# A change to a kernel

A Trainium2 kernel in raw Bass. Each change is traced through the code before it is run; then its result is given, and at the end why.

## The inputs

The reference program's inputs, by name, type and shape:

~~~text
x: float32 [8, 1024, 128]
adj: float32 [8, 1024, 1024]
nodemask: int32 [8, 1024]
L0_gnn_W_w: float32 [128, 128]
L0_gnn_W_b: float32 [128]
L0_gnn_a_w: float32 [256]
L0_gnn_a_b: float32 []
L1_gnn_Wr1: float32 [128, 128]
L1_gnn_Wx1: float32 [128, 128]
L1_gnn_b1: float32 [128]
L1_gnn_g1: float32 [128]
L1_gnn_be1: float32 [128]
L1_gnn_Wr2: float32 [128, 128]
L1_gnn_Wx2: float32 [128, 128]
L1_gnn_b2: float32 [128]
L1_gnn_g2: float32 [128]
L1_gnn_be2: float32 [128]
L1_gnn_Wr3: float32 [128, 128]
L1_gnn_Wx3: float32 [128, 128]
L1_gnn_b3: float32 [128]
L1_gnn_g3: float32 [128]
L1_gnn_be3: float32 [128]
L1_gnn_Wl: float32 [384, 128]
L1_gnn_bl: float32 [128]
L2_gnn_weight: float32 [128, 128]
L2_gnn_bias: float32 [128]
L3_gnn_U: float32 [128, 128]
~~~

## The kernel

This version passes the check below. Parts that the changes do not touch are left out, as marked.

~~~python
import itertools
from contextlib import ExitStack
import concourse.bass as bass
from concourse import mybir
ALU = mybir.AluOpType
ACT = mybir.ActivationFunctionType
F32 = mybir.dt.float32
BF16 = mybir.dt.bfloat16
F16 = mybir.dt.float16
I32 = mybir.dt.int32
F8 = mybir.dt.float8e5
U16 = mybir.dt.uint16
AX = mybir.AxisListType.X
P = 128
HALF = 512
# ... lines 16 to 27 left out
        self.B, self.N, self.D = x.shape
        self.NB = self.N // P
        self.T = self.B * self.NB
        self.NH = self.N // HALF
        self.HB = HALF // P
# ... lines 33 to 49 left out
def along_features(col, d):
    return col.unsqueeze(2).to_broadcast([P, col.shape[1], d])
# ... lines 52 to 63 left out
        last = v.bn_aggr(w["pair"][:, t, :], w["part"][:, t, :])
# ... lines 65 to 76 left out
def norm_apply(nc, act, x, out, w, b, done):
    s = w["stat"]
    act.wait_ge(w["scale_ready"], b + 1)
    act.sem_inc(w["passed"], 1)
    for t in range(s.shape[2]):
        last = nc.scalar.activation(out[:, t, :], x(t), ACT.Relu, bias=s[:, 2, t:t + 1], scale=s[:, 1, t:t + 1])
    last.then_inc(done, 1)
# ... lines 84 to 95 left out
    def sb(self, name, shape, dt):
        return self.stack.enter_context(self.nc.sbuf_tensor(f"{self.tag}_{name}", shape, dt))
    def ps(self, name, shape, dt=F32):
        return self.stack.enter_context(self.nc.psum_tensor(f"{self.tag}_{name}", shape, dt))
    def sem(self, name):
        self.sems.append(self.nc.alloc_semaphore(f"{self.tag}_{name}"))
        return self.sems[-1]
# ... lines 103 to 117 left out
def attention_phase(nc, z, A, K):
    B, N, NB, D, T = z.B, z.N, z.NB, z.D, z.T
    W, PITCH = D + 2, D + 8
    CB = 2
    NC = NB // CB
    NA = 3
    order = [(i + 1) % B for i in range(B)]
    with Scope(nc, "att") as s:
        adjT = [s.sb("adjT0", [P, NB, N], F32), K["keepadj"]]
# ... lines 127 to 150 left out
        acc = [s.ps(f"acc{i}", [P, 2, 2, 256]) for i in range(NA)]
# ... lines 152 to 158 left out
        h_ready, score_ready, exp_ready, rhs_ready = (s.sem(n) for n in ("h_ready", "score_ready", "exp_ready", "rhs_ready"))
        sums_ready, sums_done, adj_used, bits_ready, columns_ready = (s.sem(n) for n in (
            "sums_ready", "sums_done", "adj_used", "bits_ready", "columns_ready"))
# ... lines 162 to 166 left out
        with nc.Block() as block:
# ... lines 168 to 319 left out
            def _(dve):
# ... lines 321 to 330 left out
                def score_sums(i):
                    dve.wait_ge(h_ready, i + 1)
# ... lines 333 to 339 left out
                def bits(i, c):
                    dve.wait_ge(chunk_loaded[i % 2][c], 16 * (i // 2 + 1))
                    sl = slice(c * CB, (c + 1) * CB)
                    v.tensor_scalar(K["T8"][:, order[i], sl, :], adjT[i % 2][:, sl, :], 0.0, None, ALU.is_gt, saturate=False).then_inc(bits_ready, 1)
                def finish(i, k):
                    n = i * 2 + k
                    a = acc[n % NA]
                    tile = order[i] * NB + 4 * k
                    dve.wait_ge(sums_ready, n + 1)
                    v.tensor_copy(K["rowsum"][:, tile:tile + 4].rearrange("p (k e) -> p k e", e=2), a[:, :, :, D + 1])
                    gk = G[i % 2][:, 4 * k:4 * k + 4].rearrange("p (k e) -> p k e", e=2)
                    v.tensor_tensor(q4[:, 0], a[:, :, :, D], gk, ALU.mult)
                    dve.drain()
                    v.reciprocal(q4[:, 1], q4[:, 0])
                    dve.drain()
                    v.tensor_tensor(q4[:, 2], q4[:, 1], gk, ALU.mult)
                    dve.drain()
                    for e in range(4):
                        xs = K["X"][:, tile + e, :]
                        last = v.scalar_tensor_tensor(xs, a[:, e // 2, e % 2, 0:D], q4[:, 2, e // 2, e % 2:e % 2 + 1], xs,
                                                      ALU.mult, ALU.add)
                    dve.drain().then_inc(sums_done, 1)
# ... lines 362 to 364 left out
                last.then_inc(abc_ready, 1)
# ... lines 366 to 404 left out
def removal_phase(nc, z, A, K):
    B, N, NB = z.B, z.N, z.NB
# ... lines 407 to 414 left out
    with Scope(nc, "rem") as s:
        cand = [s.sb(f"cand{i}", [P, B, 2 * P], F16) for i in range(2)]
        final = [s.sb(f"final{i}", [P, B, 2 * P], BF16) for i in range(2)]
        entry = [s.sb(f"entry{i}", [P, B, 2 * P], BF16) for i in range(2)]
# ... lines 419 to 448 left out
        with nc.Block() as block:
# ... lines 450 to 460 left out
            def _(pe):
# ... lines 462 to 470 left out
                def codes(nb, c):
# ... lines 472 to 483 left out
                    mm.then_inc(ring_ready, 1)
# ... lines 485 to 492 left out
                def far_codes(nb, graphs):
                    n0, f0 = nb * P, (nb + 1) * P
                    for b in graphs:
# ... lines 496 to 503 left out
                        if f0 < N:
                            mm.then_inc(ring_ready, 1)
                def current(nb, graphs):
                    for b in graphs:
# ... lines 508 to 513 left out
                        mm.then_inc(ring_ready, 1)
# ... lines 515 to 519 left out
                def lost(nb, spans, par, hits, n, done):
# ... lines 521 to 533 left out
                    mm.then_inc(done, 1)
# ... lines 535 to 538 left out
                for nb in range(NB):
# ... lines 540 to 565 left out
                    add(pk[0:1, 2, :], K["ones16"][:, 0:1], moved[:]).then_inc(flag_sum, 1)
# ... lines 567 to 578 left out
            def _(act):
# ... lines 580 to 586 left out
                def codes(nb, c):
                    o = take()
                    a.activation(cand[nb % 2][:, 4 * c:4 * c + 4, 0:wide(nb)], o[:].rearrange("p (e k) -> p e k", e=4)[:, :, 0:wide(nb)],
                                 ACT.Identity, bias=minus4096[:, 0:1]).then_inc(cand_ready, 1)
                    act.drain().then_inc(ring_free, 1)
                def distances(nb, graphs):
                    act.wait_ge(far_params, nb + 1)
                    for b in graphs:
# ... lines 595 to 598 left out
                        bias = shift[nb % 2][:, b:b + 1]
# ... lines 600 to 605 left out
                def current(nb, graphs):
                    for b in graphs:
# ... lines 608 to 610 left out
                        act.sem_inc(cur_ready, 1)
# ... lines 612 to 635 left out
            def _(dve):
# ... lines 637 to 666 left out
                def hits(nb, k, done):
                    for b in range(B):
                        last = v.tensor_scalar(hit[:, b, 0:k], cand[nb % 2][:, b, 0:k], 1.0, c1[:, b:b + 1], ALU.add, ALU.is_equal)
                        if b % 4 == 3:
                            last.then_inc(done, 1)
# ... lines 672 to 755 left out
def fuse_phase(nc, z, A, K, scratch):
    B, N, NB, NH, HB, D = z.B, z.N, z.NB, z.NH, z.HB, z.D
# ... lines 758 to 760 left out
    NR, NM = 2, 2
    NC, CB = NB // 2, 2
    NP, NW = len(pieces), NB * NH
    ZW, AW = D + 1, 170
    T8 = K["T8"]
    adjT = K["adj"]
    with Scope(nc, "fuse") as s:
# ... lines 768 to 770 left out
        hT = s.sb("hT", [P, N], F32)
# ... lines 772 to 781 left out
        acc = s.ps("acc", [P, 3, HALF])
# ... lines 783 to 788 left out
        h_ready, hT_ready, z_ready, ones_ready, sums_ready = (s.sem(n) for n in (
# ... lines 790 to 811 left out
        with nc.Block() as block:
            @block.sync
            def _(sp):
                def load_adjacency(b, c):
                    sl = slice(c * CB, (c + 1) * CB)
                    sp.dma_start(adjT[b % 2][:, sl, :], graph(A["adj_cols"], b)[:, sl, :]).then_inc(chunk_loaded[b % 2][c], 16)
                for c in range(NC):
                    load_adjacency(1, c)
                for b in range(B):
                    for c in range(NC):
                        sl = slice(c * CB, (c + 1) * CB)
                        sp.wait_ge(masked, b * NW + (c + 1) * CB * NH)
                        sp.dma_start(graph(scratch["keptT"], b)[:, sl, :], adjT[b % 2][:, sl, :]).then_inc(stored[c], 16)
# ... lines 825 to 835 left out
            def _(pe):
                t = nc.tensor
                def ranks(b, nb):
                    for q in of_block(nb):
# ... lines 840 to 844 left out
                        for jb in range(last_jb + 1):
                            a = max(jb * P, lo)
                            mm = t.matmul(prank[n % NR][:, a - lo:hi - lo], T8[:, b, jb, nb * P:(nb + 1) * P],
                                          K["fore8"][:, a - jb * P:hi - jb * P], start=(jb == 0), stop=(jb == last_jb))
                        mm.then_inc(rank_ready, 1)
                def masks(b, pb, hf):
# ... lines 851 to 855 left out
                    own, up = (pb + 1) * P - c0, max(0, pb * P - c0)
# ... lines 857 to 862 left out
                    for e in range(HB):
                        qb = hf * HB + e
                        piece = o[:, e * P:(e + 1) * P]
                        if qb >= pb:
                            mm = t.matmul(piece, low[:, low0[qb] + pb * P:low0[qb] + (pb + 1) * P], K["ident16"][:],
                                          start=False, stop=(e == HB - 1))
                        else:
                            mm = t.matmul(piece, T8[:, b, pb, qb * P:(qb + 1) * P], K["minus8"][:],
                                          start=False, stop=(e == HB - 1))
                    mm.then_inc(mask_ready, 1)
                def side_work(kind, b, half):
# ... lines 874 to 876 left out
                    if kind == "turn_h":
                        if b > 0:
                            pe.wait_ge(h_ready, b)
                    elif kind == "turn_r":
                        pe.wait_ge(r_ready, b * 2 + half + 1)
                    else:
                        pe.wait_ge(hT_ready, b * 2 + half + 1)
                    for e in range(HB):
                        ib = half * HB + e
                        if kind == "turn_h":
                            mm = t.transpose(miscv[:, e, :], h[:, ib, :], K["ident"][:])
                        elif kind == "turn_r":
                            mm = t.transpose(miscv[:, e, :], o[b % 2][:, ib, :], K["ident"][:])
                        else:
                            mm = t.matmul(miscv[:, e, :], hT[:, ib * P:(ib + 1) * P], K["Wr0" if kind == "z" else "Wx0"][:],
                                          start=True, stop=True)
                    mm.then_inc(misc_ready, 1)
                def sums(b, jb):
                    if jb == 0 and b == 0:
                        pe.wait_ge(ones_ready, 1)
                    pe.wait_ge(z_ready, b * 2 + jb // HB + 1)
                    pe.wait_ge(masked, b * NW + (jb + 1) * NH)
                    for ib in range(NB):
                        if jb == 0 and b > 0 and ib % 3 == 0:
                            pe.wait_ge(acc_free, 3 * (b - 1) + ib // 3 + 1)
                        mm = t.matmul(acc_tile(ib)[:, 0:ZW], adjT[b % 2][:, jb, ib * P:(ib + 1) * P], zz[:, jb, :],
                                      start=(jb == 0 and ib % 3 == 0), stop=(jb == NB - 1), skip_group_check=True)
                    mm.then_inc(added, 1)
                    if jb == NB - 1:
                        pe.drain().then_inc(sums_ready, 1)
# ... lines 907 to 933 left out
            def _(act):
# ... lines 935 to 947 left out
                def side_copy(kind, b, half):
# ... lines 949 to 951 left out
                    cols = slice(half * HALF, (half + 1) * HALF)
                    if kind == "turn_h":
                        a.activation(hT[:, cols], misc[:], ACT.Copy).then_inc(hT_ready, 1)
                    elif kind == "turn_r":
                        a.activation(turned(T8, b)[:, cols], misc[:], ACT.Copy).then_inc(rT_ready, 1)
                    else:
                        a.activation(zz[:, half * HB:(half + 1) * HB, 0:D], miscv, ACT.Copy).then_inc(z_ready, 1)
                    act.drain().then_inc(misc_free, 1)
                def squares(b, half):
# ... lines 961 to 964 left out
                    ts = slice(half * HB, (half + 1) * HB)
                    a.activation(nrm[:, 1, ts], nrm[:, 0, ts], ACT.Sqrt).then_inc(len_ready, 1)
                def rectified(b, half):
                    act.wait_ge(w_ready, b * 2 + half + 1)
                    for ib in range(half * HB, (half + 1) * HB):
                        last = a.activation(o[b % 2][:, ib, :], o[b % 2][:, ib, :], ACT.Relu, scale=nrm[:, 4, ib:ib + 1])
                    last.then_inc(r_ready, 1)
# ... lines 972 to 998 left out
            def _(dve):
# ... lines 1000 to 1008 left out
                def masked_rows(b, pb):
                    if b > 0:
                        dve.wait_ge(chunk_loaded[b % 2][pb // CB], 16 * ((b + 1) // 2))
                    for hf in range(NH):
                        n = b * NW + pb * NH + hf
                        sl = slice(hf * HALF, (hf + 1) * HALF)
# ... lines 1015 to 1018 left out
                def projected(b, half):
                    dve.wait_ge(misc_ready, use_number[("o2", b, half)] + 1)
                    v.tensor_tensor(o[b % 2][:, half * HB:(half + 1) * HB, :], miscv, along_tiles(K["vec"][:, V_B1, :], HB), ALU.add)
                    dve.drain().then_inc(misc_free, 1)
                def outputs(b):
                    rdeg = K["rdeg"][:, b * NB:(b + 1) * NB]
                    dve.wait_ge(sums_ready, b + 1)
# ... lines 1026 to 1037 left out
                    dve.sem_inc(out_ready, 1)
                def weights(b, half):
                    dve.wait_ge(len_ready, b * 2 + half + 1)
                    ts = slice(half * HB, (half + 1) * HB)
# ... lines 1042 to 1074 left out
def keep_busy(t, K, out, count):
    for _ in range(count):
        t.matmul(out, K["ident16"][:], K["fore8"][:, 0:HALF], start=True, stop=True)
# ... lines 1078 to 1090 left out
def batch_deviation(nc, act, K, w):
    act.wait_ge(w["var_ready"], 1)
    nc.scalar.activation(w["col"][:, 2:3], w["col"][:, 1:2], ACT.Sqrt, bias=K["eps"][:, 0:1]).then_inc(w["dev_ready"], 1)
def layer_phase(nc, z, A, K, scratch, layer, seq, follow):
    B, N, NB, NH, HB, D = z.B, z.N, z.NB, z.NH, z.HB, z.D
    NS = 4
    T8 = K["T8"]
    adjT = K["adj"]
# ... lines 1099 to 1102 left out
    with Scope(nc, f"lay{layer}") as s:
        bl = s.sb("bl", [P, 2, D], F32) if final else None
        x_added = s.sem("x_added")
        hT = K["h"][:].rearrange("p t d -> p (t d)")
# ... lines 1107 to 1115 left out
        acc = [[s.ps(f"acc{i}{k}", [P, HB, D]) for k in range(2)] for i in range(2)]
        loaded = [s.sem(f"loaded{i}") for i in range(2)]
        ring_free = [s.sem(f"ring_free{i}") for i in range(NS)]
        ring_ready, hT_ready, z_ready, sums_ready, adj_used, acc_free = (s.sem(n) for n in (
# ... lines 1120 to 1128 left out
        with nc.Block() as block:
            @block.sync
            def _(sp):
                def load(source, g, par, c, done):
                    sl = slice(c * NB // 2, (c + 1) * NB // 2)
                    sp.dma_start(adjT[par][:, sl, :], graph(source, g)[:, sl, :]).then_inc(done[par], 16)
                def load_row(q):
                    g, jb = rows[q]
                    if q >= NF:
                        sp.wait_ge(row_bits, q - NF + 1)
                    sp.dma_start(rowf[q % NF][:], block_rows(A["adj_rows"], g, jb)).then_inc(row_loaded[q % NF], 16)
                for q in range(NF if PER else 0):
                    load_row(q)
                for i in range(B):
                    if i + 2 < B:
                        sp.wait_ge(adj_used, i + 1)
# ... lines 1145 to 1149 left out
                    if i + 2 >= B and follow is not None:
                        sp.wait_ge(adj_used, i + 1)
# ... lines 1152 to 1154 left out
            def _(pe):
                t = nc.tensor
                def project(i, kind):
                    n = use_number[(i, kind)]
                    half = int(kind[1])
                    if n >= NS:
                        pe.wait_ge(ring_free[n % NS], n // NS)
                    if kind[0] == "r":
                        pe.wait_ge(r_ready, i * 2 + half + 1)
                    else:
                        pe.wait_ge(hT_ready, i + 1)
                    for e in range(HB):
                        ib = half * HB + e
                        if kind[0] == "r":
                            mm = t.transpose(ring[n % NS][:, e, :], o[i % 2][:, ib, :], K["ident"][:])
                        else:
                            weight = {"z": K[f"Wr{layer}"][:], "o": K[f"Wx{layer}"][:], "y": K["Wl"][:, layer - 1, :]}[kind[0]]
                            mm = t.matmul(ring[n % NS][:, e, :], hT[:, ib * P:(ib + 1) * P], weight, start=True, stop=True)
                    mm.then_inc(ring_ready, 1)
                def sums(i, k):
                    for ib in range(k * HB, (k + 1) * HB):
                        for jb in range(NB):
                            mm = t.matmul(acc[i % 2][k][:, ib % HB, :], adjT[i % 2][:, jb, ib * P:(ib + 1) * P], zz[i % 2][:, jb, :],
                                          start=(jb == 0), stop=(jb == NB - 1))
                    mm.then_inc(sums_ready, 1)
# ... lines 1180 to 1182 left out
                for i in range(B + 1):
                    if i < B:
                        pe.wait_ge(z_ready, i * 2 + 2)
                        if i >= 2:
                            pe.wait_ge(loaded[i % 2], 32 * (i // 2))
# ... lines 1188 to 1195 left out
                    if i < B:
                        sums(i, 1)
                        pe.drain().then_inc(adj_used, 1)
# ... lines 1199 to 1210 left out
            def _(act):
                a = nc.scalar
                def z_copy(i, half):
                    n = use_number[(i, f"z{half}")]
                    act.wait_ge(ring_ready, n + 1)
                    a.activation(zz[i % 2][:, half * HB:(half + 1) * HB, :], ring[n % NS][:], ACT.Copy).then_inc(z_ready, 1)
                    act.drain().then_inc(ring_free[n % NS], 1)
                def squares(i, half):
# ... lines 1219 to 1222 left out
                    ts = slice(half * HB, (half + 1) * HB)
                    a.activation(nrm[:, 1, ts], nrm[:, 0, ts], ACT.Sqrt).then_inc(len_ready, 1)
                def rectified(i, half):
                    act.wait_ge(w_ready, i * 2 + half + 1)
                    for ib in range(half * HB, (half + 1) * HB):
                        last = a.activation(o[i % 2][:, ib, :], o[i % 2][:, ib, :], ACT.Relu, scale=nrm[:, 4, ib:ib + 1])
                    last.then_inc(r_ready, 1)
                def turned_copy(i, half):
                    n = use_number[(i, f"r{half}")]
                    act.wait_ge(ring_ready, n + 1)
                    a.activation(turned(T8, seq[i])[:, half * HALF:(half + 1) * HALF], ring[n % NS][:].rearrange("p t d -> p (t d)"),
                                 ACT.Copy).then_inc(rT_ready, 1)
                    act.drain().then_inc(ring_free[n % NS], 1)
# ... lines 1236 to 1238 left out
                for i in range(B + 1):
                    if i == B:
                        for half in range(2):
                            squares(i - 1, half)
                            rectified(i - 1, half)
                            turned_copy(i - 1, half)
# ... lines 1245 to 1252 left out
                    if 0 < i < B:
                        for half in range(2):
                            turned_copy(i - 1, half)
            @block.gpsimd
            def _(pool):
                g = nc.gpsimd
                for i in range(B if final else 0):
                    pool.wait_ge(x_added, 2 * i + 2)
                    for tile in range(seq[i] * NB, (seq[i] + 1) * NB, 2):
                        x = K["X"][:, tile:tile + 2, :]
                        g.tensor_tensor(bl[:], along_tiles(K["vec"][:, V_BL, :], 2), along_features(K["mask"][:, tile:tile + 2], D),
                                        ALU.mult)
                        pool.drain()
                        g.tensor_tensor(x, x, bl[:], ALU.add)
                        pool.drain()
            @block.vector
            def _(dve):
                v = nc.vector
                def entry(i):
                    if i > 0:
                        dve.wait_ge(ring_ready, use_number[(i - 1, "y1")] + 1)
                    v.tensor_scalar(hT, turned(T8, seq[i]), w["col"][:, 4:5], w["col"][:, 5:6], ALU.mult, ALU.add).then_inc(hT_ready, 1)
                def projected(i, half):
                    n = use_number[(i, f"o{half}")]
                    dve.wait_ge(ring_ready, n + 1)
                    v.tensor_tensor(o[i % 2][:, half * HB:(half + 1) * HB, :], ring[n % NS][:],
                                    along_tiles(K["vec"][:, V_B1 + layer, :], HB), ALU.add)
                    dve.drain().then_inc(ring_free[n % NS], 1)
                def into_x(i, half):
                    n = use_number[(i, f"y{half}")]
                    dve.wait_ge(ring_ready, n + 1)
                    for e in range(HB):
                        tile = seq[i] * NB + half * HB + e
                        x = K["X"][:, tile, :]
                        v.scalar_tensor_tensor(x, ring[n % NS][:, e, :], K["mask2"][:, tile:tile + 1], x, ALU.mult, ALU.add)
                    dve.drain().then_inc(ring_free[n % NS], 1)
                    dve.sem_inc(x_added, 1)
                def outputs(i, k):
                    dve.wait_ge(sums_ready, i * 2 + k + 1)
                    for e in range(HB):
# ... lines 1293 to 1295 left out
                        v.scalar_tensor_tensor(out, acc[i % 2][k][:, e, :], K["rdeg"][:, tile:tile + 1], out, ALU.mult, ALU.add)
                    dve.drain().then_inc(out_ready, 1)
                    if k == 1:
                        dve.sem_inc(acc_free, 1)
                def weights(i, half):
                    dve.wait_ge(len_ready, i * 2 + half + 1)
                    ts, tile = slice(half * HB, (half + 1) * HB), seq[i] * NB + half * HB
                    v.tensor_scalar(nrm[:, 2, ts], nrm[:, 1, ts], NORM_EPS, None, ALU.max)
                    dve.drain()
                    v.reciprocal(nrm[:, 3, ts], nrm[:, 2, ts])
                    dve.drain()
                    v.tensor_tensor(nrm[:, 4, ts], nrm[:, 3, ts], K["mask"][:, tile:tile + HB], ALU.mult).then_inc(w_ready, 1)
                def batch_statistics(i, half):
                    dve.wait_ge(rT_ready, i * 2 + half + 1)
                    v.bn_stats(K["bnpart"][:, i * 2 + half, :], turned(T8, seq[i])[:, half * HALF:(half + 1) * HALF])
                def row_compare(q):
                    g, jb = rows[q]
                    dve.wait_ge(row_loaded[q % NF], 16 * (q // NF + 1))
                    v.tensor_scalar(row_slot(T8, g, jb), rowf[q % NF][:], 0.0, None, ALU.is_gt, saturate=False).then_inc(row_bits, 1)
                def beside(i):
                    for half in range(2):
                        projected(i, half)
                    for half in range(2):
                        into_x(i, half)
                    if i + 1 < B:
                        entry(i + 1)
                batch_columns(nc, dve, K, w, layer - 1)
                entry(0)
                beside(0)
                for i in range(B + 1):
                    if i == B:
                        for half in range(2):
                            outputs(i - 1, half)
                            weights(i - 1, half)
                        for half in range(2):
                            batch_statistics(i - 1, half)
                    else:
                        if i > 0:
                            outputs(i - 1, 0)
                            outputs(i - 1, 1)
                        for k in range(PER):
                            row_compare(i * PER + k)
                        if i > 0:
                            weights(i - 1, 0)
                            weights(i - 1, 1)
                        if i + 1 < B:
                            beside(i + 1)
                        if i > 0:
                            batch_statistics(i - 1, 0)
                            batch_statistics(i - 1, 1)
def first_parts(K, d):
    return K["spare"][:, 0:12 * d].bitcast(BF16).rearrange("p (q t d) -> p q t d", q=3, d=d)
def gcn_phase(nc, z, A, K, first_loaded):
    B, N, NB, NH, HB, D = z.B, z.N, z.NB, z.NH, z.HB, z.D
    with Scope(nc, "gcn") as s:
        adjT = K["adj"]
# ... lines 1352 to 1375 stand in the diff
                for b in range(2, B):
                    sp.wait_ge(adj_used, b - 1)
                    for half in range(2):
                        sl = of_half(half)
                        sp.dma_start(adjT[b % 2][:, sl, :], graph(A["adj_cols"], b)[:, sl, :]).then_inc(loaded[b % 2], 16)
# ... lines 1381 to 1433 stand in the diff
                batch_deviation(nc, act, K, c)
                def entry(b):
                    for half in range(2):
# ... lines 1437 to 1443 stand in the diff
                def normalise(b):
                    s_ = w["stat"]
                    for half in range(2):
                        ts = of_half(half)
# ... lines 1448 to 1475 stand in the diff
                    pool.wait_ge(h_ready, 2 * b + 2)
                    x = tiles(K["X"], b, NB)
                    nc.gpsimd.tensor_tensor(x, x, along_tiles(K["vec"][:, V_BIAS2, :], NB), ALU.add)
                    pool.drain().then_inc(bias_added, 1)
# ... lines 1480 to 1492 stand in the diff
                    dve.drain()
                    for t in range(half * HB, (half + 1) * HB):
                        last = v.bn_aggr(w["pair"][:, t, :], w["part"][:, t, :])
                    last.then_inc(w["mean_ready"], 1)
                def scales(b, half):
# ... lines 1498 to 1503 stand in the diff
                def normalise(b):
                    update(b, 0)
                    means(b, 0)
                    update(b, 1)
                    scales(b, 0)
                    means(b, 1)
                    scales(b, 1)
                def degrees():
                    v.tensor_scalar(dw[:, 0, :], K["rowsum"][:], 1.0, None, ALU.add)
                    dve.drain()
                    v.tensor_scalar(dw[:, 2, :], dw[:, 0, :], 0.0, None, ALU.is_equal)
                    dve.drain()
                    v.tensor_tensor(dw[:, 0, :], dw[:, 0, :], dw[:, 2, :], ALU.add)
                    dve.drain()
                    v.reciprocal(dw[:, 1, :], dw[:, 0, :]).then_inc(deg_ready, 1)
                    v.tensor_scalar(dw[:, 2, :], dw[:, 2, :], -1.0, 1.0, ALU.mult, ALU.add)
                    dve.wait_ge(dinv_ready, 1)
# ... lines 1521 to 1547 stand in the diff
                    v.tensor_tensor(h[:], h[:], pt[:, 0], ALU.subtract)
                    dve.drain()
                    v.tensor_copy(pt[:, 1], h[:])
                    dve.drain()
                    v.tensor_tensor(pt[:, 2], h[:], pt[:, 1], ALU.subtract)
# ... lines 1553 to 1573 stand in the diff
        T8 = K["T8"]
        rows = K["adj"]
        NC, G = NB // 2, B // 2
        chunk_loaded = [[s.sem(f"chunk_loaded{i}_{c}") for c in range(NC)] for i in range(2)]
        h = [K["h"], s.sb("h1", [P, NB, D], F32)]
        parts = [first_parts(K, D), s.sb("parts1", [P, 3, NB, D], BF16)]
        aggT = s.sb("aggT", [P, N], F32)
        res = [s.sb(f"res{i}", [P, NB, D], F32) for i in range(2)]
        rcol = s.sb("rcol", [P, z.T], F32)
        w = norm_buffers(s.sb, s.sem, "n", NB)
        agg = [s.ps(f"agg{i}", [P, N]) for i in range(2)]
        pr = s.ps("pr", [P, NB, D])
        bits_ready, first_cast, parts_ready, agg_half, aggT_half, pr_half, pr_read, res_ready, normalised = (s.sem(n) for n in (
            "bits_ready", "first_cast", "parts_ready", "agg_half", "aggT_half", "pr_half", "pr_read", "res_ready", "normalised"))
        stored = [s.sem(f"stored{i}") for i in range(2)]
        def bits_of(g, jb):
            return row_slot(T8, g, jb) if g < G else T8[:, 2 * (g - G) + jb // 4, jb % 4, :]
        with nc.Block() as block:
            @block.sync
            def _(sp):
                def load_rows(b):
                    for c in range(NC):
                        if b >= G + 2:
                            sp.wait_ge(bits_ready, (b - 2 - G) * NC + c + 1)
                        sl = slice(c * 2, c * 2 + 2)
                        sp.dma_start(rows[b % 2][:, sl, :], graph(A["adj_rows"], b)[:, sl, :]).then_inc(chunk_loaded[b % 2][c], 16)
                def store(b, k):
                    sp.wait_ge(res_ready, b * 2 + k + 1)
                    sl = slice(k * HB, (k + 1) * HB)
                    sp.dma_start(graph(out, b)[:, sl, :], res[b % 2][:, sl, :]).then_inc(stored[b % 2], 16)
                load_rows(G)
                load_rows(G + 1)
                for b in range(B):
                    if G + 2 + b < B:
                        load_rows(G + 2 + b)
                    for k in range(2):
                        store(b, k)
                for i in range(2):
                    sp.wait_ge(stored[i], 32 * (B // 2))
            @block.tensor
            def _(pe):
                t = nc.tensor
                def aggregate(b):
# ... lines 1617 to 1620 left out
                    for hf in range(NH):
                        sl = slice(hf * HALF, (hf + 1) * HALF)
                        for jb in range(NB):
                            for q in range(3):
                                mm = t.matmul(agg[b % 2][:, sl], parts[b % 2][:, q, jb, :], bits_of(b, jb)[:, sl],
                                              start=(jb == 0 and q == 0), stop=(jb == NB - 1 and q == 2))
                        mm.then_inc(agg_half, 1)
                def project(b):
                    if b > 0:
                        pe.wait_ge(pr_read, b)
                    for hf in range(NH):
                        pe.wait_ge(aggT_half, b * NH + hf + 1)
                        for ib in range(hf * HB, (hf + 1) * HB):
                            mm = t.matmul(pr[:, ib, :], aggT[:, ib * P:(ib + 1) * P], K["U"][:], start=True, stop=True)
                        mm.then_inc(pr_half, 1)
                for b in range(B):
                    aggregate(b)
                    project(b)
            @block.scalar
            def _(act):
                a = nc.scalar
                def normalise(b):
                    norm_root(nc, act, K, w, b - 1)
                    norm_apply(nc, act, lambda t: K["X"][:, b * NB + t, :], h[b % 2][:], w, b - 1, normalised)
                def cast(b):
                    act.drain()
                    a.activation(parts[b % 2][:, 0], h[b % 2][:], ACT.Copy).then_inc(first_cast, 1)
                def turned_sums(b, hf):
                    act.wait_ge(agg_half, b * NH + hf + 1)
                    if b > 0:
                        act.wait_ge(pr_half, (b - 1) * NH + hf + 1)
                    sl = slice(hf * HALF, (hf + 1) * HALF)
                    a.activation(aggT[:, sl], agg[b % 2][:, sl], ACT.Copy).then_inc(aggT_half, 1)
                normalise(1)
                cast(1)
                for b in range(B):
                    turned_sums(b, 0)
                    if b + 2 < B:
                        normalise(b + 2)
                    turned_sums(b, 1)
# ... lines 1661 to 1663 left out
            def _(dve):
                v = nc.vector
                def mean(b):
                    norm_mean(nc, dve, tiles(K["X"], b, NB), w)
                def split(b):
                    pt, x = parts[b % 2], h[b % 2]
                    dve.wait_ge(first_cast, b)
                    v.tensor_tensor(x[:], x[:], pt[:, 0], ALU.subtract)
                    dve.drain()
                    v.tensor_copy(pt[:, 1], x[:])
                    dve.drain()
                    v.tensor_tensor(pt[:, 2], x[:], pt[:, 1], ALU.subtract)
# ... lines 1676 to 1681 left out
                def finish(b, lo, hi):
                    cols = slice(b * NB + lo, b * NB + hi)
                    r = res[b % 2][:, lo:hi, :]
                    dve.wait_ge(pr_half, b * NH + (hi - 1) // HB + 1)
                    v.tensor_tensor(r, pr[:, lo:hi, :], along_features(rcol[:, cols], D), ALU.mult)
                    if hi == NB:
                        dve.drain().then_inc(pr_read, 1)
                    else:
                        dve.drain()
                    v.scalar_tensor_tensor(r, r, 0.0, K["X"][:, cols, :], ALU.max, ALU.add).then_inc(res_ready, 2 * (hi - lo) // NB)
# ... lines 1692 to 1694 left out
                for b in range(B):
# ... lines 1696 to 1707 left out
                    if b + 1 < B:
                        finish(b, 0, NB)
# ... lines 1710 to 1712 left out
def build_program(nc, A, out):
    z = Shapes(A["x"], A["adj_rows"])
    B, N, D, T = z.B, z.N, z.D, z.T
    scratch = {"keptT": nc.dram_tensor("keptT", (B, N, N), F32, kind="Internal").ap()}
    with ExitStack() as ctx:
        K = {}
# ... lines 1719 to 1748 left out
        with Scope(nc, "next") as s:
            first_loaded = [s.sem(f"first_loaded{i}") for i in range(2)]
# ... lines 1751 to 1779 left out
~~~

## The check

Each version is built for the chip and then run in the instruction-level simulator with its race detector on. The run must end, and the outputs must be finite and agree with the reference within bounds. A version can fail by a data race, a semaphore race, a deadlock, NaN or inf, wrong values, a read of memory that it has not written, or a refusal by the build. The simulator fills memory that was never written with NaN and refuses most reads of bytes that still belong to an earlier tile. The race detector takes semaphore waits and drains, with what follows from them, as order. Queue order serves between TensorE's matmuls and transposes, except in the row-tile case below; on another engine it does not order a compute instruction's write after an earlier compute instruction's read, whatever the distance. It also counts as data races, when nothing orders them, two engines on one PSUM bank and 32-partition quadrant, reads included; two matmuls from different row tiles of one tiling mode into one bank and quadrant; and two Pool instructions in which different Q7 cores both read or both write the same 16 partitions, the cores being counted from each operand's start partition. A wait on an engine's compute instruction covers its earlier compute instructions. Most reads of SBUF or PSUM bytes last written under another tensor's name are refused, padding included.

## Change 1, to the kernel above

~~~diff
--- before.py
+++ after.py
@@ -1352,24 +1352,25 @@
         T8 = K["T8"]
         loaded = [s.sem(f"loaded{i}") for i in range(2)]
         c = dict(col=s.sb("col", [P, 8], F32), var_ready=s.sem("var_ready"), dev_ready=s.sem("dev_ready"))
-        h = K["h"]
-        hT = K["spare"][:, 0:N]
         eT = K["spare"][:, N:2 * N]
+        hs = [s.sb(f"hs{i}", [P, NB, D], F32) for i in range(2)]
+        aggT = s.sb("aggT", [P, N], F32)
         y = s.sb("y", [P, HB, D], F32)
-        sup = [s.sb(f"sup{i}", [P, NB, D], F32) for i in range(2)]
         dinv = s.sb("dinv", [P, z.T], F32)
         dw = s.sb("dw", [P, 3, z.T], F32)
         w = norm_buffers(s.sb, s.sem, "n", NB)
-        tp = s.ps("tp", [P, N])
+        agg = [s.ps(f"agg{i}", [P, N]) for i in range(2)]
         pr = [s.ps(f"pr{i}", [P, NB, D]) for i in range(2)]
-        acc = [s.ps(f"acc{i}", [P, HB, D]) for i in range(2)]
-        adj_used, cols_ready, eT_ready, hT_ready, h_ready, tp_ready, pr_ready, sup_ready, sums_ready, sums_read = (s.sem(n) for n in (
-            "adj_used", "cols_ready", "eT_ready", "hT_ready", "h_ready", "tp_ready", "pr_ready", "sup_ready", "sums_ready", "sums_read"))
+        adj_used, cols_ready, eT_ready, h_ready, loop_added, jump_ready, agg_ready, aggT_ready, pr_ready, pr_read, jump_read = (s.sem(n) for n in (
+            "adj_used", "cols_ready", "eT_ready", "h_ready", "loop_added", "jump_ready", "agg_ready", "aggT_ready", "pr_ready", "pr_read", "jump_read"))
         deg_ready, dinv_ready, bias_added = s.sem("deg_ready"), s.sem("dinv_ready"), s.sem("bias_added")
         def of_half(half):
             return slice(half * HB, (half + 1) * HB)
-        def projected(b, k, half):
-            return 4 * b + 2 * k + half + 1
+        def adjacency_there(engine, b):
+            if b < 2:
+                engine.wait_ge(first_loaded[b], 32)
+            else:
+                engine.wait_ge(loaded[b % 2], 32 * (b // 2))
         with nc.Block() as block:
             @block.sync
             def _(sp):
@@ -1381,53 +1382,43 @@
             @block.tensor
             def _(pe):
                 t = nc.tensor
-                def turn(b, half):
-                    pe.wait_ge(h_ready, 2 * b + half + 1)
-                    for ib in range(half * HB, (half + 1) * HB):
-                        mm = t.transpose(tp[:, ib * P:(ib + 1) * P], h[:, ib, :], K["ident"][:])
-                    mm.then_inc(tp_ready, 1)
-                def project(b, k):
+                def jump(b):
                     for half in range(2):
-                        pe.wait_ge(hT_ready if k else eT_ready, 2 * b + half + 1)
+                        pe.wait_ge(eT_ready, 2 * b + half + 1)
+                        if b > 0:
+                            pe.wait_ge(jump_read, 2 * (b - 1) + half + 1)
                         for ib in range(half * HB, (half + 1) * HB):
-                            if k:
-                                mm = t.matmul(pr[1][:, ib, :], hT[:, ib * P:(ib + 1) * P], K["W2"][:], start=True, stop=True)
-                            else:
-                                mm = t.matmul(pr[0][:, ib, :], eT[:, ib * P:(ib + 1) * P], K["Wl"][:, 2, :], start=True, stop=True)
-                        mm.then_inc(pr_ready, 1)
-                def sums(b, ibs):
-                    for ib in ibs:
-                        for jb in range(NB):
-                            mm = t.matmul(acc[ib // HB][:, ib % HB, :], adjT[b % 2][:, jb, ib * P:(ib + 1) * P],
-                                          sup[b % 2][:, jb, :], start=(jb == 0), stop=(jb == NB - 1))
-                    return mm
-                keep_busy(t, K, tp[:, 0:HALF], 12)
-                project(0, 0)
-                keep_busy(t, K, acc[1][:].rearrange("p e d -> p (e d)"), 22)
-                turn(0, 0)
-                turn(0, 1)
-                project(0, 1)
+                            mm = t.matmul(pr[0][:, ib, :], eT[:, ib * P:(ib + 1) * P], K["Wl"][:, 2, :], start=True, stop=True)
+                        mm.then_inc(jump_ready, 1)
+                def sums(b, hf):
+                    sl = slice(hf * HALF, (hf + 1) * HALF)
+                    for jb in range(NB):
+                        if hf == 0 and jb % HB == 0:
+                            pe.wait_ge(h_ready, 2 * b + jb // HB + 1)
+                        mm = t.matmul(agg[b % 2][:, sl], hs[b % 2][:, jb, :], adjT[b % 2][:, jb, sl], start=(jb == 0), stop=(jb == NB - 1))
+                    mm.then_inc(agg_ready, 1)
+                def project(b, hf):
+                    pe.wait_ge(aggT_ready, 2 * b + hf + 1)
+                    if b > 0:
+                        pe.wait_ge(pr_read, 2 * (b - 1) + hf + 1)
+                    for ib in range(hf * HB, (hf + 1) * HB):
+                        mm = t.matmul(pr[1][:, ib, :], aggT[:, ib * P:(ib + 1) * P], K["W2"][:], start=True, stop=True)
+                    mm.then_inc(pr_ready, 1)
+                keep_busy(t, K, agg[0][:, 0:HALF], 12)
+                jump(0)
+                keep_busy(t, K, agg[1][:, 0:HALF], 22)
+                jump(1)
                 for b in range(B):
-                    if b + 1 < B:
-                        project(b + 1, 0)
-                    pe.wait_ge(sup_ready, 2 * b + 2)
-                    if b < 2:
-                        pe.wait_ge(first_loaded[b], 32)
-                    else:
-                        pe.wait_ge(loaded[b % 2], 32 * (b // 2))
+                    pe.wait_ge(loop_added, b + 1)
+                    sums(b, 0)
                     if b > 0:
-                        pe.wait_ge(sums_read, 2 * b - 1)
-                    sums(b, range(0, 4)).then_inc(sums_ready, 1)
-                    if b > 0:
-                        pe.wait_ge(sums_read, 2 * b)
-                    sums(b, range(4, 6))
-                    if b + 1 < B:
-                        turn(b + 1, 0)
-                        turn(b + 1, 1)
-                    sums(b, range(6, 8)).then_inc(sums_ready, 1)
+                        project(b - 1, 1)
+                    if b + 2 < B:
+                        jump(b + 2)
+                    sums(b, 1)
                     pe.drain().then_inc(adj_used, 1)
-                    if b + 1 < B:
-                        project(b + 1, 1)
+                    project(b, 0)
+                project(B - 1, 1)
             @block.scalar
             def _(act):
                 a = nc.scalar
@@ -1437,7 +1428,7 @@
                         if b == 0:
                             act.wait_ge(cols_ready, 1)
                         else:
-                            act.wait_ge(pr_ready, projected(b - 1, 0, half))
+                            act.wait_ge(jump_ready, 2 * (b - 1) + half + 1)
                         sl = slice(half * HALF, (half + 1) * HALF)
                         a.activation(eT[:, sl], turned(T8, b)[:, sl], ACT.Identity, scale=c["col"][:, 4:5], bias=c["col"][:, 5:6])\
                             .then_inc(eT_ready, 1)
@@ -1448,28 +1439,32 @@
                         act.wait_ge(w["mean_ready"], 2 * b + half + 1)
                         a.activation(s_[:, 0, ts], w["pair"][:, ts, 1], ACT.Sqrt, bias=K["eps"][:, 0:1]).then_inc(w["std_ready"], 1)
                         act.wait_ge(w["scale_ready"], 2 * b + half + 1)
+                        if b >= 2:
+                            act.wait_ge(agg_ready, 2 * (b - 2) + 2)
                         for t in range(half * HB, (half + 1) * HB):
-                            last = a.activation(h[:, t, :], K["X"][:, b * NB + t, :], ACT.Relu, bias=s_[:, 2, t:t + 1],
+                            last = a.activation(hs[b % 2][:, t, :], K["X"][:, b * NB + t, :], ACT.Relu, bias=s_[:, 2, t:t + 1],
                                                 scale=s_[:, 1, t:t + 1])
                         last.then_inc(h_ready, 1)
-                def turned_copy(b):
-                    for half in range(2):
-                        act.wait_ge(tp_ready, 2 * b + half + 1)
-                        sl = slice(half * HALF, (half + 1) * HALF)
-                        a.activation(hT[:, sl], tp[:, sl], ACT.Copy).then_inc(hT_ready, 1)
+                def turned_sums(b, hf):
+                    act.wait_ge(agg_ready, 2 * b + hf + 1)
+                    if b > 0:
+                        act.wait_ge(pr_ready, 2 * (b - 1) + hf + 1)
+                    sl = slice(hf * HALF, (hf + 1) * HALF)
+                    a.activation(aggT[:, sl], agg[b % 2][:, sl], ACT.Copy).then_inc(aggT_ready, 1)
                 entry(0)
+                act.wait_ge(deg_ready, 1)
+                a.activation(dinv[:], dw[:, 1, :], ACT.Sqrt).then_inc(dinv_ready, 1)
+                entry(1)
+                normalise(0)
                 for b in range(B):
-                    normalise(b)
-                    if b == 0:
-                        act.wait_ge(deg_ready, 1)
-                        a.activation(dinv[:], dw[:, 1, :], ACT.Sqrt).then_inc(dinv_ready, 1)
-                    if b > 0 and b + 1 < B:
-                        entry(b + 1)
-                    turned_copy(b)
-                    if b == 0:
-                        entry(1)
+                    if b + 2 < B:
+                        entry(b + 2)
+                    if b + 1 < B:
+                        normalise(b + 1)
+                    turned_sums(b, 0)
+                    turned_sums(b, 1)
                 norm_root(nc, act, K, w, 2 * B)
-                norm_apply(nc, act, lambda t: K["X"][:, t, :], h[:], w, 2 * B, h_ready)
+                norm_apply(nc, act, lambda t: K["X"][:, t, :], K["h"][:], w, 2 * B, h_ready)
             @block.gpsimd
             def _(pool):
                 for b in range(B):
@@ -1480,13 +1475,19 @@
             @block.vector
             def _(dve):
                 v = nc.vector
+                def self_loops(b):
+                    adjacency_there(dve, b)
+                    for jb in range(NB):
+                        own = adjT[b % 2][:, jb, jb * P:(jb + 1) * P]
+                        last = v.tensor_tensor(own, own, K["ident"][:], ALU.add)
+                    last.then_inc(loop_added, 1)
                 def update(b, half):
-                    dve.wait_ge(pr_ready, projected(b, 0, half))
+                    dve.wait_ge(jump_ready, 2 * b + half + 1)
                     for ib in range(half * HB, (half + 1) * HB):
                         tile = b * NB + ib
                         v.scalar_tensor_tensor(K["X"][:, tile, :], pr[0][:, ib, :], K["mask2"][:, tile:tile + 1], K["X"][:, tile, :],
                                                ALU.mult, ALU.add)
-                    dve.drain()
+                    dve.drain().then_inc(jump_read, 1)
                 def means(b, half):
                     for t in range(half * HB, (half + 1) * HB):
                         v.bn_stats(w["part"][:, t, :], K["X"][:, b * NB + t, :])
@@ -1498,6 +1499,8 @@
                     s_, ts = w["stat"], of_half(half)
                     dve.wait_ge(w["std_ready"], 2 * b + half + 1)
                     v.reciprocal(s_[:, 1, ts], s_[:, 0, ts])
+                    dve.drain()
+                    v.tensor_tensor(s_[:, 1, ts], s_[:, 1, ts], dinv[:, b * NB + half * HB:b * NB + (half + 1) * HB], ALU.mult)
                     dve.drain()
                     v.scalar_tensor_tensor(s_[:, 2, ts], s_[:, 1, ts], -1.0, w["pair"][:, ts, 0], ALU.mult, ALU.mult)\
                         .then_inc(w["scale_ready"], 1)
@@ -1521,27 +1524,18 @@
                     dve.drain()
                     v.tensor_tensor(dinv[:], dinv[:], dw[:, 2, :], ALU.mult)
                     dve.drain()
-                def support(b):
-                    for half in range(2):
-                        dve.wait_ge(pr_ready, projected(b, 1, half))
-                        ts = of_half(half)
-                        v.tensor_tensor(sup[b % 2][:, ts, :], pr[1][:, ts, :],
-                                        along_features(dinv[:, b * NB + half * HB:b * NB + (half + 1) * HB], D), ALU.mult)
-                        dve.drain().then_inc(sup_ready, 1)
                 def finish(b, k):
-                    dve.wait_ge(sums_ready, 2 * b + k + 1)
+                    dve.wait_ge(pr_ready, 2 * b + k + 1)
                     cols = slice(b * NB + HB * k, b * NB + HB * (k + 1))
                     xs = K["X"][:, cols, :]
-                    v.tensor_tensor(y[:], acc[k][:], sup[b % 2][:, of_half(k), :], ALU.add)
-                    dve.drain().then_inc(sums_read, 1)
-                    v.tensor_tensor(y[:], y[:], along_features(dinv[:, cols], D), ALU.mult)
-                    dve.drain()
+                    v.tensor_tensor(y[:], pr[1][:, of_half(k), :], along_features(dinv[:, cols], D), ALU.mult)
+                    dve.drain().then_inc(pr_read, 1)
                     if k == 0:
                         dve.wait_ge(bias_added, b + 1)
                     v.tensor_tensor(xs, xs, y[:], ALU.add)
                     dve.drain()
                 def next_parts():
-                    pt = first_parts(K, D)
+                    pt, h = first_parts(K, D), K["h"]
                     dve.wait_ge(h_ready, 2 * B + 1)
                     v.tensor_copy(pt[:, 0], h[:])
                     dve.drain()
@@ -1553,21 +1547,23 @@
                     dve.drain()
                 batch_columns(nc, dve, K, c, 2)
                 dve.drain().then_inc(cols_ready, 1)
+                degrees()
                 normalise(0)
-                degrees()
-                support(0)
+                self_loops(0)
                 for b in range(B):
                     if b + 1 < B:
                         normalise(b + 1)
-                    else:
+                    if b > 0:
+                        finish(b - 1, 1)
+                    if b + 1 == B:
                         norm_mean(nc, dve, tiles(K["X"], 0, NB), w)
                         norm_scale(nc, dve, w, 2 * B)
+                    if b + 1 < B:
+                        self_loops(b + 1)
                     finish(b, 0)
                     if b + 1 == B:
                         next_parts()
-                    finish(b, 1)
-                    if b + 1 < B:
-                        support(b + 1)
+                finish(B - 1, 1)
 def maxdeg_phase(nc, z, A, K, out):
     B, N, NB, NH, HB, D = z.B, z.N, z.NB, z.NH, z.HB, z.D
     with Scope(nc, "l3") as s:
~~~

### Trace

1. Hunks in order.
 - Buffers: `h`, `hT`, `sup`, `tp` and `acc` go. `hs` (two), `aggT` and `agg` (two, PSUM) come. Semaphores are renamed, and `adjacency_there` is added.
 - PE: `turn` goes. `jump`, `sums` into `agg`, and `project` from `aggT` are new, with a new loop order.
 - ACT: `entry` waits on `jump_ready`, `normalise` writes `hs`, `turned_sums` replaces `turned_copy`, and the order changes.
 - DVE: `self_loops` is new. `update` increments `jump_read`, `scales` folds in `dinv`, `support` goes, `finish` reads `pr[1]`, and `degrees` moves first.

2. Shapes: is N = 1024, with NB = 8, HB = 4, D = 128? The `ibs` ranges up to 8 and `range(2)` halves agree with that. Each `agg[i]` takes 4 KiB per partition, two banks, so the pair takes four. `pr` takes four more. Total 8 banks, which fits; `tp` 2 + `pr` 4 + `acc` 2 also made 8. SBUF: `sup` frees 8 KiB, while `hs` and `aggT` take 12 KiB, so growth is 4 KiB. The full total cannot be formed. `maxdeg_phase` holds `h1` 4, `parts1` 6, `aggT` 4 and `res` 8 KiB over the same persistent buffers, against about 14 KiB plus small tensors here, so space gives no finding.

3. Algebra. `matmul(agg[b % 2][:, sl], hs[b % 2][:, jb, :], adjT[b % 2][:, jb, sl], ...)` gives agg[d, i] = sum over j of hs[j, d]·adjT[j, i]. Then `matmul(pr[1][:, ib, :], aggT[:, ib * P:(ib + 1) * P], K["W2"][:])` gives rows i of agg.T·W2. The old form was dinv·(A·sup + sup) with sup = dinv·(h·W2). The `+ sup` becomes the identity added to diagonal blocks `adjT[b % 2][:, jb, jb * P:(jb + 1) * P]`. The inner dinv becomes part of the scale: stat 1 = dinv/std, stat 2 = -stat 1·mean. Since dinv >= 0, it passes through Relu. A zero dinv gives hs = 0, as sup was 0. Values agree. Each `agg` output is 512 fp32, one bank; the Trainium skill's PSUM page allows exactly that per matmul.

4. Is `dinv` ready for `scales(0, 0)`? DVE runs `degrees()` before `normalise(0)`. It waits `dinv_ready`, multiplies, then drains. ACT reaches its `deg_ready` wait after `entry(0)`, which waits `cols_ready`, raised by DVE before `degrees()`. No cycle, and the value is written. The new in-place multiply in `scales` has a drain on each side.

5. `eT` and `pr[0]`. `entry(1)` half 0 waits `jump_ready` 1, half 1 waits 2: jump(0) has read those columns. jump(1) waits `eT_ready` 3 and 4 and `jump_read` 1 and 2, raised by update(0,0) and update(0,1) at drains. A half of `pr[0]` is exactly one bank, so update(b,0) on DVE beside jump(b) half 1 meets a different bank. jump(b+1) half 0 waits that read. For a middle trip, PE b=3 runs jump(5): eT 11 and 12, `jump_read` 9 and 10, from normalise(4) on DVE in its b=3. Closed.

6. `agg` reuse: `sums` has no semaphore dedicated to ACT's read. Does sums(2,0) overwrite agg[0] while turned_sums(0,0) reads it? In PE trip 1, `project(b - 1, 1)` is project(0,1), which waits `aggT_ready` 2, raised by turned_sums(0,1). The wait covers the earlier ACT read, so sums(2,*) starts after both. In general project(b-2,1) runs in trip b-1. The `keep_busy` writes to `agg` are PE before PE, and the first real matmul has `start=True`. Within a trip, ACT reads bank 0 while sums(b,1) writes bank 1. Closed.

7. `aggT` and `pr[1]`. turned_sums(b,hf) waits `pr_ready` 2(b-1)+hf+1. The increments come in the order project(0,0), project(0,1), project(1,0), so the value names project(b-1,hf). project(b,hf) waits `pr_read` 2(b-1)+hf+1. The finishes run in order (0,0), (0,1), (1,0), so it names finish(b-1,hf). Both counts match.

8. `hs` reuse: normalise(2) waits `agg_ready` 2, so sums(0,1) has finished with hs[0]. `h_ready` runs 2b+1, 2b+2 and finally 2B+1. The PE waits at jb 0 and jb 4 ask for 2b+1 and 2b+2. Closed.

9. Adjacency. `self_loops(b)` waits `first_loaded[b]` 32, or `loaded[b % 2]` 32·(b//2); graph 4 asks 64, after two graphs of two transfers in slot 0. PE no longer waits for the DMA itself; `loop_added` b+1 carries it, and its last increment covers the earlier DVE adds. The SP reload of b=2 waits `adj_used` 1, the PE drain after sums(0,1), itself after the DVE add. Ordered throughout. The later phase reloads `K["adj"]` from DRAM, so added identities do not leak.

10. Deadlock, first trips. ACT: entry(0), dinv, entry(1), normalise(0), entry(2) needing jump(1), normalise(1), turned_sums(0,*). PE: jump(0), jump(1) needing update(0,*), sums(0,0) needing `loop_added` 1, jump(2) needing entry(2) and update(1,*), sums(0,1), project(0,0). DVE: normalise(0), self_loops(0), normalise(1), self_loops(1), finish(0,0). update(1,0) needs jump(1), before PE's first trip; scales(1,*) needs ACT normalise(1), which needs no sums. All advance.

11. Middle trip b. DVE normalise(b+1) needs ACT normalise(b+1), behind turned_sums(b-1,1), which needs sums(b-1,1). That PE step needs jump(b+1), whose inputs are entry(b+1) and update(b,*), from earlier trips. finish(b-1,1) needs project(b-1,1), behind sums(b,0), which needs `loop_added` b+1 from DVE trip b-1. self_loops(b+1) needs `adj_used` b from PE trip b-1. No edge points forward.

12. Last trip. DVE does finish(B-2,1), then `norm_scale` waits on ACT, which first finishes turned_sums(B-1,1). That needs sums(B-1,1) and project(B-2,1), whose `pr_read` came from finish(B-3,1). project(B-1,0) needs finish(B-2,0), done. It ends with finish(B-1,1), whose project(B-1,1) needs finish(B-2,1), done too.

13. X and the shared statistics. Pool adds bias to graph b after `h_ready` 2b+2; finish(b,0) waits `bias_added` b+1, and finish(b,1) follows on DVE. stat for b+1 is rewritten only after `std_ready` from ACT, which covers ACT's earlier reads. `norm_mean` on graph 0 follows both its finishes, for more than one graph.

14. `next_parts` writes spare columns 0 to 1535, overlapping `eT` at 1024 to 2047. The last jump was awaited by update(B-1,*) on DVE long before. `h` there is `K["h"]`, fully written by `norm_apply` before `h_ready` 2B+1. The removed `hT` view leaves no printed reader. `self_loops` operands all begin at partition 0 and are fp32 in SBUF, legal on VectorE.

15. Weighing: no fault was found. The riskiest new access is sums(b,*) overwriting `agg[b % 2]` with no semaphore dedicated to ACT's read; project(b-2,1)'s `pe.wait_ge(aggT_ready, 2 * b + hf + 1)` closes it. The remaining doubt is the SBUF total. The forecast is a pass.

Verdict before the run: it passes the check (chance of passing: 90 in 100).

### Result

The version passed the check. It also gave the right result on a Trainium2 chip.

## Why change 1 passed

A near version failed with a data race:

~~~text
PsumBankConflict: PSUM bank conflict (core 0): PE WRITE(gcn_pr0) and the earlier DVE READ(gcn_pr0) both use PSUM bank 4, partitions 0-31, and nothing orders them: the earlier instruction is DVE instruction #2219 and engine PE is only synchronized with DVE instructions through #2213.
[cut]
~~~

From that version to this one (the hunks that bear on the fault; 3 others are left out):

~~~diff
--- before.py
+++ after.py
@@ -1362,7 +1362,7 @@
         agg = [s.ps(f"agg{i}", [P, N]) for i in range(2)]
         pr = [s.ps(f"pr{i}", [P, NB, D]) for i in range(2)]
-        adj_used, cols_ready, eT_ready, h_ready, loop_added, jump_ready, agg_ready, aggT_ready, pr_ready, pr_read, h_used = (s.sem(n) for n in (
-            "adj_used", "cols_ready", "eT_ready", "h_ready", "loop_added", "jump_ready", "agg_ready", "aggT_ready", "pr_ready", "pr_read", "h_used"))
-        deg_ready, dinv_ready, bias_added, next_ready = s.sem("deg_ready"), s.sem("dinv_ready"), s.sem("bias_added"), s.sem("next_ready")
+        adj_used, cols_ready, eT_ready, h_ready, loop_added, jump_ready, agg_ready, aggT_ready, pr_ready, pr_read, jump_read = (s.sem(n) for n in (
+            "adj_used", "cols_ready", "eT_ready", "h_ready", "loop_added", "jump_ready", "agg_ready", "aggT_ready", "pr_ready", "pr_read", "jump_read"))
+        deg_ready, dinv_ready, bias_added = s.sem("deg_ready"), s.sem("dinv_ready"), s.sem("bias_added")
         def of_half(half):
             return slice(half * HB, (half + 1) * HB)
@@ -1386,4 +1386,6 @@
                     for half in range(2):
                         pe.wait_ge(eT_ready, 2 * b + half + 1)
+                        if b > 0:
+                            pe.wait_ge(jump_read, 2 * (b - 1) + half + 1)
                         for ib in range(half * HB, (half + 1) * HB):
                             mm = t.matmul(pr[0][:, ib, :], eT[:, ib * P:(ib + 1) * P], K["Wl"][:, 2, :], start=True, stop=True)
@@ -1412,6 +1414,6 @@
                     if b > 0:
                         project(b - 1, 1)
-                    if 0 < b and b + 1 < B:
-                        jump(b + 1)
+                    if b + 2 < B:
+                        jump(b + 2)
                     sums(b, 1)
                     pe.drain().then_inc(adj_used, 1)
@@ -1487,5 +1488,5 @@
                         v.scalar_tensor_tensor(K["X"][:, tile, :], pr[0][:, ib, :], K["mask2"][:, tile:tile + 1], K["X"][:, tile, :],
                                                ALU.mult, ALU.add)
-                    dve.drain()
+                    dve.drain().then_inc(jump_read, 1)
                 def means(b, half):
                     for t in range(half * HB, (half + 1) * HB):
~~~

The place most easily broken is `pr[0]`: PE rewrites it in `jump(b)` while DVE may still read the previous graph's product in `update(b - 1, half)`. The `eT_ready` wait gives no order, because `entry` on ACT waits only for `jump_ready`, which says PE has finished, not that DVE has read. The line that holds is `pe.wait_ge(jump_read, 2 * (b - 1) + half + 1)`, paired with `dve.drain().then_inc(jump_read, 1)`.

The near version lacks both lines. Its message names a PE write and an earlier DVE read of `gcn_pr0` in bank 4: `agg` fills four banks, so bank 4 is half 0 of `pr[0]`. The pair is likely `update(0, 0)` against `jump(1)`, whose latest order after DVE came through `deg_ready`, which follows `cols_ready` and precedes `update(0, 0)`. Its later `jump(b + 1)` came after `sums(b, 0)`, whose `h_ready` waits already follow `update(b, *)`.

This version also moves the jump to `jump(b + 2)` in trip b. In trip 0, `h_ready` covers only `update(0, *)`, so `jump(2)` needs `jump_read` 3 and 4.

The rule comes from the check, and the PSUM page of the Trainium skill agrees: TensorE writing and VectorE reading one bank and quadrant must be ordered. Before the change, `turn` waited for `h_ready`, which follows `update`, ahead of the next `project(b + 1, 0)`.

The trace in hindsight. Step 5 decided it: the recount gives `jump_read` 1 and 2 for `jump(1)`, and 9 and 10 with `eT_ready` 11 and 12 for `jump(5)`, as it says. The near version fails at that access. Step 15 names `agg` as the riskiest access instead; its closing wait is sound.

The pass settles step 2's SBUF total, which could not be formed. Steps 12 and 13 rested partly on the left-out bodies of `norm_mean`, `norm_scale` and `norm_root`.

To carry over. When a PSUM tile's next matmul is moved earlier, check that its waits include the VectorE read of the previous contents, not just the chain that prepares its SBUF operand.
